# Layer-0 binarisation moved from the Vector engine to the Scalar engine, with paired means, a four-slot row-sum ring and a longer mean lead

A Trainium2 kernel in raw Bass, reviewed for correctness before it was run.

## The reference

~~~python
import numpy as np
import jax
import jax.numpy as jnp
def _softmax(x, axis=-1):
    return jax.nn.softmax(x, axis=axis)
def _gelu(x):
    return jax.nn.gelu(x, approximate=True)
def _silu(x):
    return jax.nn.silu(x)
def _sigmoid(x):
    return jax.nn.sigmoid(x)
def _layernorm(x, axis=-1, eps=1e-5):
    m = jnp.mean(x, axis=axis, keepdims=True)
    v = jnp.var(x, axis=axis, keepdims=True)
    return (x - m) / jnp.sqrt(v + eps)
def _scatter_add(tgt, idx, src, axis=0):
    return tgt.at[idx].add(src)
def _segment_sum(src, seg, n):
    return jax.ops.segment_sum(src, seg, n)
kernel_name = 'mk_conv_preact_d2_conv_nhwc256_b5a441'
def setup_inputs(seed: int = 0):
    np.random.seed(seed)
    _w = jnp.asarray
    def _rec_inputs():
        import jax
        import jax.numpy as jnp
        _gk = jax.random.key(seed)
        x = -8.268e-05 + 0.9999 * jax.random.normal(jax.random.fold_in(_gk, 1), (16, 112, 112, 256), jnp.float32)
        return x
    x = _rec_inputs()
    def _L0_conv_setup():
        import jax, jax.numpy as jnp
        import numpy as np
        @jax.custom_vjp
        def ste_sign(x):
            return jnp.where(x >= 0, jnp.ones((), x.dtype), -jnp.ones((), x.dtype))
        def _ste_fwd(x):
            return (ste_sign(x), x)
        def _ste_bwd(x, g):
            return (g * (jnp.abs(x) <= 1).astype(g.dtype),)
        ste_sign.defvjp(_ste_fwd, _ste_bwd)
        key = jax.random.key(seed)
        k1, k2 = jax.random.split(key)
        x = jax.random.normal(k1, (16, 112, 112, 256), dtype=jnp.float32)
        kernel = jax.random.normal(k2, (3, 3, 256, 1), dtype=jnp.float32) * 0.1
        return {'x': x, 'kernel': kernel}
    _L0_conv_all = _L0_conv_setup()
    _L0_conv_in = {k: v for k, v in _L0_conv_all.items() if k in ('kernel', )}
    del _L0_conv_all
    def _L1_conv_setup():
        import jax, jax.numpy as jnp
        import numpy as np
        @jax.custom_vjp
        def ste_sign(x):
            return jnp.where(x >= 0, jnp.ones((), x.dtype), -jnp.ones((), x.dtype))
        def _ste_fwd(x):
            return (ste_sign(x), x)
        def _ste_bwd(x, g):
            return (g * (jnp.abs(x) <= 1).astype(g.dtype),)
        ste_sign.defvjp(_ste_fwd, _ste_bwd)
        key = jax.random.key(seed)
        k1, k2 = jax.random.split(key)
        x = jax.random.normal(k1, (16, 112, 112, 256), dtype=jnp.float32)
        kernel = jax.random.normal(k2, (3, 3, 256, 1), dtype=jnp.float32) * 0.1
        return {'x': x, 'kernel': kernel}
    _L1_conv_all = _L1_conv_setup()
    _L1_conv_in = {k: v for k, v in _L1_conv_all.items() if k in ('kernel', )}
    del _L1_conv_all
    return {
        "x": x,
        "L0_conv_kernel": _L0_conv_in["kernel"],
        "L1_conv_kernel": _L1_conv_in["kernel"],
    }
def reference(x, L0_conv_kernel, L1_conv_kernel):
    import jax
    import jax.numpy as jnp
    def _L0_conv_ref(x, kernel):
        import jax, jax.numpy as jnp
        import numpy as np
        @jax.custom_vjp
        def ste_sign(x):
            return jnp.where(x >= 0, jnp.ones((), x.dtype), -jnp.ones((), x.dtype))
        def _ste_fwd(x):
            return (ste_sign(x), x)
        def _ste_bwd(x, g):
            return (g * (jnp.abs(x) <= 1).astype(g.dtype),)
        ste_sign.defvjp(_ste_fwd, _ste_bwd)
        xq = ste_sign(x)
        kq = ste_sign(kernel)
        kh, kw, C, mult = kernel.shape
        rhs = kq.reshape(kh, kw, 1, C * mult)
        out = jax.lax.conv_general_dilated(xq, rhs, window_strides=(1, 1), padding='SAME', feature_group_count=C, dimension_numbers=('NHWC', 'HWIO', 'NHWC'))
        return out
    def _L1_conv_ref(x, kernel):
        import jax, jax.numpy as jnp
        import numpy as np
        @jax.custom_vjp
        def ste_sign(x):
            return jnp.where(x >= 0, jnp.ones((), x.dtype), -jnp.ones((), x.dtype))
        def _ste_fwd(x):
            return (ste_sign(x), x)
        def _ste_bwd(x, g):
            return (g * (jnp.abs(x) <= 1).astype(g.dtype),)
        ste_sign.defvjp(_ste_fwd, _ste_bwd)
        xq = ste_sign(x)
        kq = ste_sign(kernel)
        kh, kw, C, mult = kernel.shape
        rhs = kq.reshape(kh, kw, 1, C * mult)
        out = jax.lax.conv_general_dilated(xq, rhs, window_strides=(1, 1), padding='SAME', feature_group_count=C, dimension_numbers=('NHWC', 'HWIO', 'NHWC'))
        return out
    def _gn(v, G=32, eps=1e-5):
        B_, H_, W_, C_ = v.shape
        g = v.reshape(B_, H_, W_, G, C_ // G)
        m = jnp.mean(g, axis=(1, 2, 4), keepdims=True)
        s = jnp.var(g, axis=(1, 2, 4), keepdims=True)
        return ((g - m) / jnp.sqrt(s + eps)).reshape(v.shape)
    def _ln_c(v, eps=1e-6):
        m = jnp.mean(v, axis=-1, keepdims=True)
        s = jnp.var(v, axis=-1, keepdims=True)
        return (v - m) / jnp.sqrt(s + eps)
    def _ln_t(v, eps=1e-5):
        m = jnp.mean(v, axis=-1, keepdims=True)
        s = jnp.var(v, axis=-1, keepdims=True)
        return (v - m) / jnp.sqrt(s + eps)
    def _to_tokens(v):
        B_, H_, W_, C_ = v.shape
        return v.reshape(B_, H_ * W_, C_)
    def _from_tokens(t, like):
        return t.reshape(like.shape)
    x = x + _L0_conv_ref(_gn(x), L0_conv_kernel)
    x = x + _L1_conv_ref(_gn(x), L1_conv_kernel)
    return x
_drawn_inputs = setup_inputs
def setup_inputs(seed=0):
    import zlib
    import numpy as np
    out = dict(_drawn_inputs(seed))
    spreads = {}
    factors = {}
    for name, (base, spread) in spreads.items():
        noise = np.random.default_rng([zlib.crc32(name.encode()), seed]).standard_normal(out[name].shape)
        drawn = base * np.exp(spread * noise) if base else spread * noise
        out[name] = jnp.asarray(drawn.astype(out[name].dtype))
    for name, factor in factors.items():
        out[name] = (out[name] * factor).astype(out[name].dtype)
    return out
~~~

## The kernel before

This version passed the check below.

~~~python
from contextlib import ExitStack
import concourse.bass as bass
from concourse import mybir
ALU = mybir.AluOpType
ACT = mybir.ActivationFunctionType
F32 = mybir.dt.float32
BF16 = mybir.dt.bfloat16
FP8 = mybir.dt.float8e4
U32 = mybir.dt.uint32
N, H, W, C = 16, 112, 112, 256
GROUP = 8
HALVES = 2
CH = C // HALVES
GPU = CH // GROUP
UNITS = HALVES * N
HALF_GROUPS = N * GPU
GROUPS = HALVES * HALF_GROUPS
TAPS = 3
M = 128
PITCH = 113
BANDS = CH * TAPS
GROUP_BANDS = GROUP * TAPS * PITCH
SCRATCH_W = M + BANDS * PITCH + M
COPIES = 16
PC = 128
SLOT = GROUP * PC
PIECES = 4
WP = W // PIECES
BPIECES = 4
BGROUPS = GPU // BPIECES
GUARD = M - PITCH
BPIECE_W = BGROUPS * GROUP_BANDS + GUARD
SUMS = 2
DMA = 16
def band_conv_kernel(nc, x, k0, k1, out):
    band_rows = nc.dram_tensor("band_rows", [2 * HALVES * COPIES, SCRATCH_W], FP8, kind="Internal").ap()
    with ExitStack() as ctx:
        def sb(name, shape, dt):
            return ctx.enter_context(nc.sbuf_tensor(name, shape, dt))
        def pb(name, shape, dt):
            return ctx.enter_context(nc.psum_tensor(name, shape, dt))
        def sem(name):
            return ctx.enter_context(nc.semaphore(name))
        act_x = sb("act_x", [H, 2, W, CH], F32)
        bands = [sb(f"bands{l}", [H, BPIECES * BPIECE_W], FP8) for l in range(2)]
        signs = [sb(f"signs{l}", [H, 2, GROUP, W + 2], BF16) for l in range(2)]
        rowsum = [sb(f"rowsum{l}", [H, SUMS], F32) for l in range(2)]
        averager = sb("averager", [H, M], F32)
        taps = sb("taps", [CH, 2 * HALVES, TAPS * TAPS], F32)
        unread_or_taps = sb("unread_or_taps", [CH, GROUP * W], BF16)
        unread = unread_or_taps[0:H, :].rearrange("h (c w) -> h c w", c=GROUP)
        tap_rows = unread_or_taps[:, :].bitcast(FP8)[:, 0:2 * HALVES * TAPS * PITCH].rearrange(
            "c (s d t) -> c s d t", s=2 * HALVES, d=TAPS)
        zero_rows = sb("zero_rows", [2 * HALVES * COPIES, M], FP8)
        conv_ps = [pb("conv0_ps", [M, 2, GROUP, PC], F32), pb("conv1_ps", [M, 1, GROUP, PC], F32)]
        mean_ps = [pb(f"mean{l}_ps", [M, 512], F32) for l in range(2)]
        taps_loaded = sem("taps_loaded")
        zeros_set = sem("zeros_set")
        taps_signed = sem("taps_signed")
        rows_built = sem("rows_built")
        rows_stored = sem("rows_stored")
        band_loaded = [[sem(f"band{l}_loaded{q}") for q in range(BPIECES)] for l in range(2)]
        constants_set = sem("constants_set")
        loaded = sem("loaded")
        stored = [sem(f"stored{i}") for i in range(PIECES)]
        rowsum_ready = sem("rowsum_ready")
        mean_ready = [sem("mean0_ready"), sem("mean1_ready")]
        sign_ready = [sem("sign0_ready"), sem("sign1_ready")]
        conv_ready = [sem("conv0_ready"), sem("conv1_ready")]
        added = [sem("added0"), sem("added1")]
        by_channel = act_x[:, :, :, :].rearrange("p u w c -> p c (u w)")
        def group_of(g):
            return by_channel[:, bass.ds((g & (GPU - 1)) * GROUP, GROUP),
                              bass.ds((g & (2 * GPU - 1)) // GPU * W, W)]
        block = ctx.enter_context(nc.Block())
        def valid(g):
            return not isinstance(g, int) or 0 <= g < GROUPS
        def later(g, by):
            return not isinstance(g, int) or g >= by
        @block.sync
        def _(sp):
            def piece(dram, half, n, i):
                return dram[n, :, i * WP:(i + 1) * WP, half * CH:(half + 1) * CH]
            def held(u, i):
                return act_x[:, u % 2, i * WP:(i + 1) * WP, :]
            def load(half, n, u, i):
                sp.dma_start(held(u, i), piece(x, half, n, i)).then_inc(loaded, DMA)
            def store(half, n, u, i):
                sp.dma_start(piece(out, half, n, i), held(u, i)).then_inc(stored[i], DMA)
            def turn(half, n, parity, next_half, next_n, nth):
                sp.wait_ge(added[1], (nth + 1) * GPU)
                for i in range(PIECES):
                    store(half, n, parity, i)
                if next_n is None:
                    return
                sp.wait_ge(loaded, (nth + 2) * PIECES * DMA)
                for i in range(PIECES):
                    sp.wait_ge(stored[i], (nth + 1) * DMA)
                    load(next_half, next_n, parity, i)
            for i in range(PIECES):
                load(0, 0, 0, i)
            sp.wait_ge(loaded, PIECES * DMA)
            for i in range(PIECES):
                load(0, 1, 1, i)
            for half in range(HALVES):
                with sp.Fori(0, N // 2 - 1) as pair:
                    for parity in range(2):
                        n = pair * 2 + parity
                        turn(half, n, parity, half, n + 2, n + half * N)
                for parity in range(2):
                    more = half + 1 < HALVES
                    turn(half, N - 2 + parity, parity, half + 1, parity if more else None,
                         half * N + N - 2 + parity)
            for i in range(PIECES):
                sp.wait_ge(stored[i], UNITS * DMA)
        @block.gpsimd
        def _(pool):
            nc.gpsimd.memset(averager[:, :], 1.0 / (H * W * GROUP))
            for l in range(2):
                for edge in (0, W + 1):
                    last = nc.gpsimd.memset(signs[l][:, :, :, edge:edge + 1], 0.0)
            last.then_inc(constants_set, 1)
            for l, k in enumerate((k0, k1)):
                pool.dma_start(taps[:, l * HALVES:(l + 1) * HALVES, :],
                               k.rearrange("(h c) t -> c h t", h=HALVES)).then_inc(taps_loaded, DMA)
            pool.wait_ge(zeros_set, 2)
            pool.dma_start(band_rows[:, 0:M], zero_rows[:, :]).then_inc(rows_stored, DMA)
            pool.dma_start(band_rows[:, SCRATCH_W - M:], zero_rows[:, :]).then_inc(rows_stored, DMA)
            pool.wait_ge(rows_built, TAPS)
            for s in range(2 * HALVES):
                pool.dma_start(
                    band_rows[s * COPIES:(s + 1) * COPIES, M:M + BANDS * PITCH].rearrange("r (c t) -> c r t", c=CH),
                    tap_rows[:, s:s + 1, :, :].rearrange("c s d t -> c s (d t)").to_broadcast(
                        [CH, COPIES, TAPS * PITCH])).then_inc(rows_stored, DMA)
            pool.wait_ge(rows_stored, (2 + 2 * HALVES) * DMA)
            def load_bands(l, half, q):
                row = l * HALVES + half
                for h in range(0, H, COPIES):
                    start = row * COPIES * SCRATCH_W + M + 1 - h + q * BGROUPS * GROUP_BANDS
                    src = bass.AP(band_rows.tensor, start, [[SCRATCH_W - 1, COPIES], [1, BPIECE_W]])
                    pool.dma_start(bands[l][h:h + COPIES, q * BPIECE_W:(q + 1) * BPIECE_W],
                                   src).then_inc(band_loaded[l][q], DMA)
            for q in range(BPIECES):
                for l in range(2):
                    load_bands(l, 0, q)
            for half in range(1, HALVES):
                before = half * HALF_GROUPS - GPU
                for q in range(BPIECES):
                    for l in range(2):
                        pool.wait_ge(conv_ready[l], before + (q + 1) * BGROUPS)
                        load_bands(l, half, q)
        @block.scalar
        def _(act):
            act.wait_ge(rows_stored, (2 + 2 * HALVES) * DMA)
            def sum_rows(g, slot):
                act.wait_ge(loaded, (g // GPU + 1) * PIECES * DMA)
                if not isinstance(g, int):
                    act.wait_ge(mean_ready[0], g - (SUMS - 1))
                if later(g, 1):
                    act.wait_ge(rowsum_ready, g)
                nc.scalar.activation(unread, group_of(g), ACT.Copy,
                                     accum_out=rowsum[0][:, slot:slot + 1]).then_inc(rowsum_ready, 1)
            for g in range(SUMS):
                sum_rows(g, g)
            with act.Fori(SUMS, GROUPS, SUMS) as g0:
                for slot in range(SUMS):
                    sum_rows(g0 + slot, slot)
        def steps(eng, step, per_turn):
            first = 2
            last = GROUPS - 2 - (GROUPS - 2 - first) % per_turn
            for t in range(-2, first):
                step(t, t % per_turn)
            with eng.Fori(0, (last - first) // per_turn) as turn:
                for i in range(first, first + per_turn):
                    step(turn * per_turn + i, i % per_turn)
            for t in range(last, GROUPS + 2):
                step(t, t % per_turn)
        @block.vector
        def _(dve):
            nc.vector.memset(zero_rows[:, :], 0.0).then_inc(zeros_set, 1)
            nc.vector.memset(tap_rows[:, :, :, :], 0.0).then_inc(zeros_set, 1)
            dve.wait_ge(taps_loaded, 2 * DMA)
            nc.vector.tensor_scalar(taps[:, :, :], taps[:, :, :], 0.0, 0.5,
                                    ALU.is_ge, ALU.subtract).then_inc(taps_signed, 1)
            dve.wait_ge(taps_signed, 1)
            dve.wait_ge(zeros_set, 2)
            for dy in range(TAPS):
                nc.vector.tensor_scalar(tap_rows[:, :, :, TAPS - 1 - dy], taps[:, :, dy * TAPS:(dy + 1) * TAPS],
                                        4.0, None, ALU.mult, saturate=False).then_inc(rows_built, 1)
            dve.wait_ge(constants_set, 1)
            def sign(l, g, parity):
                dve.wait_ge(mean_ready[l], g + 1)
                if later(g, 2):
                    dve.wait_ge(conv_ready[l], g - 1)
                nc.vector.tensor_scalar(signs[l][:, parity, :, 1:W + 1], group_of(g), mean_ps[l][0:H, 0:1], 0.5,
                                        ALU.is_ge, ALU.subtract).then_inc(sign_ready[l], 1)
            def add(l, g, parity, slot):
                dve.wait_ge(conv_ready[l], g + 1)
                here = group_of(g)
                if l == 0:
                    nc.vector.scalar_tensor_tensor(here, conv_ps[0][0:H, parity, :, 0:W], 0.0, here,
                                                   ALU.add, ALU.add,
                                                   accum_out=rowsum[1][:, slot:slot + 1]).then_inc(added[0], 1)
                else:
                    nc.vector.tensor_tensor(here, conv_ps[1][0:H, 0, :, 0:W], here, ALU.add).then_inc(added[1], 1)
            def step(t, parity):
                if valid(t + 1):
                    sign(0, t + 1, 1 - parity)
                if valid(t):
                    add(0, t, parity, parity)
                if valid(t - 1):
                    sign(1, t - 1, 1 - parity)
                if valid(t - 2):
                    add(1, t - 2, parity, None)
            steps(dve, step, 2)
        @block.tensor
        def _(pe):
            pe.wait_ge(constants_set, 1)
            def mean(l, g, slot):
                pe.wait_ge(rowsum_ready if l == 0 else added[0], g + 1)
                if later(g, 1):
                    pe.wait_ge(sign_ready[l], g)
                nc.tensor.matmul(mean_ps[l][:, 0:1], averager[:, :], rowsum[l][:, slot:slot + 1],
                                 start=True, stop=True).then_inc(mean_ready[l], 1)
            def conv_waits(l, g, gi):
                q, in_piece = divmod(gi, BGROUPS)
                if in_piece == 0:
                    pe.wait_ge(band_loaded[l][q], (g // HALF_GROUPS + 1) * (H // COPIES) * DMA)
                slots = 2 - l
                if later(g, slots):
                    pe.wait_ge(added[l], g - slots + 1)
                pe.wait_ge(sign_ready[l], g + 1)
            def conv(l, gi):
                q, in_piece = divmod(gi, BGROUPS)
                slots = 2 - l
                for c in range(GROUP):
                    for dx in range(TAPS):
                        at = q * BPIECE_W + ((in_piece * GROUP + c) * TAPS + dx) * PITCH
                        last = nc.tensor.matmul(
                            conv_ps[l][:, gi % slots, c, 0:W],
                            bands[l][:, at:at + M],
                            signs[l][:, gi % 2, c, dx:dx + W],
                            start=(dx == 0), stop=(dx == TAPS - 1))
                last.then_inc(conv_ready[l], 1)
            def step(t, i):
                if valid(t - 2):
                    conv_waits(1, t - 2, (i - 2) % GPU)
                if valid(t - 1):
                    mean(1, t - 1, (i - 1) % 2)
                if valid(t - 2):
                    conv(1, (i - 2) % GPU)
                if valid(t + 1):
                    conv_waits(0, t + 1, (i + 1) % GPU)
                if valid(t + 2):
                    mean(0, t + 2, i % 2)
                if valid(t + 1):
                    conv(0, (i + 1) % GPU)
            steps(pe, step, GPU)
_INS = ["x", "L0_conv_kernel", "L1_conv_kernel"]
_OUTS = [((N, H, W, C), "float32")]
def kernel(**inputs):
    import numpy as _np
    import concourse.bacc as _bacc
    from concourse import mybir as _mybir
    from concourse.bass_utils import run_bass_kernel_spmd as _run
    nc = _bacc.Bacc("TRN2", target_bir_lowering=False, num_devices=1)
    arrays, args = {}, []
    for name in _INS:
        a = _np.asarray(inputs[name])
        if name != "x":
            a = a.reshape(TAPS * TAPS, C).T
        a = _np.ascontiguousarray(a)
        arrays[f"in_{name}_dram"] = a
        args.append(nc.dram_tensor(f"in_{name}_dram", a.shape, _mybir.dt.from_np(a.dtype), kind="ExternalInput").ap())
    for i, (shape, dtype) in enumerate(_OUTS):
        dt = _mybir.dt.from_np(_np.dtype(dtype))
        args.append(nc.dram_tensor(f"out_{i}_dram", shape, dt, kind="ExternalOutput").ap())
    band_conv_kernel(nc, *args)
    r = _run(nc, [arrays], core_ids=[0])
    return r.results[0]["out_0_dram"]
~~~

## The change

The change takes the layer-0 sign step off VectorE and runs it on ScalarE as two Sign activations. The first takes the sign of x minus the group mean, and the second maps a zero to +1 through Sign(2s+1). Means are evacuated from PSUM in negated pairs, so that they can serve as activation biases. TensorE computes the layer-0 means four groups ahead, over a four-column row-sum ring. Layer-0 signs are now ±1 instead of ±0.5, so the layer-0 taps are scaled by 2 instead of 4.

~~~diff
--- before.py
+++ after.py
@@ -29,9 +29,10 @@
 BPIECES = 4
 BGROUPS = GPU // BPIECES
 GUARD = M - PITCH
 BPIECE_W = BGROUPS * GROUP_BANDS + GUARD
-SUMS = 2
+SUMS = (4, 2)
+LEAD = 4
 DMA = 16
 def band_conv_kernel(nc, x, k0, k1, out):
     band_rows = nc.dram_tensor("band_rows", [2 * HALVES * COPIES, SCRATCH_W], FP8, kind="Internal").ap()
     with ExitStack() as ctx:
@@ -43,9 +44,11 @@
             return ctx.enter_context(nc.semaphore(name))
         act_x = sb("act_x", [H, 2, W, CH], F32)
         bands = [sb(f"bands{l}", [H, BPIECES * BPIECE_W], FP8) for l in range(2)]
         signs = [sb(f"signs{l}", [H, 2, GROUP, W + 2], BF16) for l in range(2)]
-        rowsum = [sb(f"rowsum{l}", [H, SUMS], F32) for l in range(2)]
+        rowsum = [sb(f"rowsum{l}", [H, SUMS[l]], F32) for l in range(2)]
+        minus_mean = sb("minus_mean", [H, SUMS[0]], F32)
+        ones = sb("ones", [H, 1], F32)
         averager = sb("averager", [H, M], F32)
         taps = sb("taps", [CH, 2 * HALVES, TAPS * TAPS], F32)
         unread_or_taps = sb("unread_or_taps", [CH, GROUP * W], BF16)
         unread = unread_or_taps[0:H, :].rearrange("h (c w) -> h c w", c=GROUP)
@@ -64,8 +67,10 @@
         loaded = sem("loaded")
         stored = [sem(f"stored{i}") for i in range(PIECES)]
         rowsum_ready = sem("rowsum_ready")
         mean_ready = [sem("mean0_ready"), sem("mean1_ready")]
+        means_taken = sem("means_taken")
+        compared = sem("compared")
         sign_ready = [sem("sign0_ready"), sem("sign1_ready")]
         conv_ready = [sem("conv0_ready"), sem("conv1_ready")]
         added = [sem("added0"), sem("added1")]
         by_channel = act_x[:, :, :, :].rearrange("p u w c -> p c (u w)")
@@ -114,8 +119,9 @@
             for i in range(PIECES):
                 sp.wait_ge(stored[i], UNITS * DMA)
         @block.gpsimd
         def _(pool):
+            nc.gpsimd.memset(ones[:, :], 1.0)
             nc.gpsimd.memset(averager[:, :], 1.0 / (H * W * GROUP))
             for l in range(2):
                 for edge in (0, W + 1):
                     last = nc.gpsimd.memset(signs[l][:, :, :, edge:edge + 1], 0.0)
@@ -125,9 +131,9 @@
                                k.rearrange("(h c) t -> c h t", h=HALVES)).then_inc(taps_loaded, DMA)
             pool.wait_ge(zeros_set, 2)
             pool.dma_start(band_rows[:, 0:M], zero_rows[:, :]).then_inc(rows_stored, DMA)
             pool.dma_start(band_rows[:, SCRATCH_W - M:], zero_rows[:, :]).then_inc(rows_stored, DMA)
-            pool.wait_ge(rows_built, TAPS)
+            pool.wait_ge(rows_built, 2 * TAPS)
             for s in range(2 * HALVES):
                 pool.dma_start(
                     band_rows[s * COPIES:(s + 1) * COPIES, M:M + BANDS * PITCH].rearrange("r (c t) -> c r t", c=CH),
                     tap_rows[:, s:s + 1, :, :].rearrange("c s d t -> c s (d t)").to_broadcast(
@@ -153,23 +159,50 @@
         def _(act):
             act.wait_ge(rows_stored, (2 + 2 * HALVES) * DMA)
             def sum_rows(g, slot):
                 act.wait_ge(loaded, (g // GPU + 1) * PIECES * DMA)
-                if not isinstance(g, int):
-                    act.wait_ge(mean_ready[0], g - (SUMS - 1))
                 if later(g, 1):
                     act.wait_ge(rowsum_ready, g)
                 nc.scalar.activation(unread, group_of(g), ACT.Copy,
                                      accum_out=rowsum[0][:, slot:slot + 1]).then_inc(rowsum_ready, 1)
-            for g in range(SUMS):
+            def take_means(pair, slot):
+                act.wait_ge(mean_ready[0], pair * 2 + 2)
+                nc.scalar.activation(minus_mean[:, slot:slot + 2], mean_ps[0][0:H, 0:2], ACT.Copy,
+                                     scale=-1.0).then_inc(means_taken, 1)
+            def compare(g, slot):
+                act.wait_ge(means_taken, g // 2 + 1)
+                if later(g, 2):
+                    act.wait_ge(conv_ready[0], g - 1)
+                nc.scalar.activation(signs[0][:, slot % 2, :, 1:W + 1], group_of(g), ACT.Sign,
+                                     bias=minus_mean[:, slot:slot + 1]).then_inc(compared, 1)
+            def zero_counts_as_positive(g, slot):
+                act.wait_ge(compared, g + 1)
+                s = signs[0][:, slot % 2, :, 1:W + 1]
+                nc.scalar.activation(s, s, ACT.Sign, scale=2.0, bias=ones[:, 0:1]).then_inc(sign_ready[0], 1)
+            def four(g, more):
+                for i in range(0, 4, 2):
+                    take_means((g + i) // 2, i)
+                    if later(g + i, 1):
+                        zero_counts_as_positive(g + i - 1, (i - 1) % 4)
+                    compare(g + i, i)
+                    if more:
+                        sum_rows(g + i + 4, i)
+                    zero_counts_as_positive(g + i, i)
+                    compare(g + i + 1, i + 1)
+                    if more:
+                        sum_rows(g + i + 5, i + 1)
+            for g in range(4):
                 sum_rows(g, g)
-            with act.Fori(SUMS, GROUPS, SUMS) as g0:
-                for slot in range(SUMS):
-                    sum_rows(g0 + slot, slot)
+            act.wait_ge(constants_set, 1)
+            four(0, True)
+            with act.Fori(1, GROUPS // 4 - 1) as turn:
+                four(turn * 4, True)
+            four(GROUPS - 4, False)
+            zero_counts_as_positive(GROUPS - 1, 3)
         def steps(eng, step, per_turn):
             first = 2
-            last = GROUPS - 2 - (GROUPS - 2 - first) % per_turn
-            for t in range(-2, first):
+            last = GROUPS - LEAD - (GROUPS - LEAD - first) % per_turn
+            for t in range(-LEAD, first):
                 step(t, t % per_turn)
             with eng.Fori(0, (last - first) // per_turn) as turn:
                 for i in range(first, first + per_turn):
                     step(turn * per_turn + i, i % per_turn)
@@ -184,17 +217,20 @@
                                     ALU.is_ge, ALU.subtract).then_inc(taps_signed, 1)
             dve.wait_ge(taps_signed, 1)
             dve.wait_ge(zeros_set, 2)
             for dy in range(TAPS):
-                nc.vector.tensor_scalar(tap_rows[:, :, :, TAPS - 1 - dy], taps[:, :, dy * TAPS:(dy + 1) * TAPS],
-                                        4.0, None, ALU.mult, saturate=False).then_inc(rows_built, 1)
+                for l in range(2):
+                    of = slice(l * HALVES, (l + 1) * HALVES)
+                    nc.vector.tensor_scalar(
+                        tap_rows[:, of, :, TAPS - 1 - dy], taps[:, of, dy * TAPS:(dy + 1) * TAPS],
+                        (2.0, 4.0)[l], None, ALU.mult, saturate=False).then_inc(rows_built, 1)
             dve.wait_ge(constants_set, 1)
-            def sign(l, g, parity):
-                dve.wait_ge(mean_ready[l], g + 1)
+            def sign(g, parity):
+                dve.wait_ge(mean_ready[1], g + 1)
                 if later(g, 2):
-                    dve.wait_ge(conv_ready[l], g - 1)
-                nc.vector.tensor_scalar(signs[l][:, parity, :, 1:W + 1], group_of(g), mean_ps[l][0:H, 0:1], 0.5,
-                                        ALU.is_ge, ALU.subtract).then_inc(sign_ready[l], 1)
+                    dve.wait_ge(conv_ready[1], g - 1)
+                nc.vector.tensor_scalar(signs[1][:, parity, :, 1:W + 1], group_of(g), mean_ps[1][0:H, 0:1], 0.5,
+                                        ALU.is_ge, ALU.subtract).then_inc(sign_ready[1], 1)
             def add(l, g, parity, slot):
                 dve.wait_ge(conv_ready[l], g + 1)
                 here = group_of(g)
                 if l == 0:
@@ -203,25 +239,26 @@
                                                    accum_out=rowsum[1][:, slot:slot + 1]).then_inc(added[0], 1)
                 else:
                     nc.vector.tensor_tensor(here, conv_ps[1][0:H, 0, :, 0:W], here, ALU.add).then_inc(added[1], 1)
             def step(t, parity):
-                if valid(t + 1):
-                    sign(0, t + 1, 1 - parity)
                 if valid(t):
                     add(0, t, parity, parity)
                 if valid(t - 1):
-                    sign(1, t - 1, 1 - parity)
+                    sign(t - 1, 1 - parity)
                 if valid(t - 2):
                     add(1, t - 2, parity, None)
             steps(dve, step, 2)
         @block.tensor
         def _(pe):
             pe.wait_ge(constants_set, 1)
             def mean(l, g, slot):
                 pe.wait_ge(rowsum_ready if l == 0 else added[0], g + 1)
-                if later(g, 1):
-                    pe.wait_ge(sign_ready[l], g)
-                nc.tensor.matmul(mean_ps[l][:, 0:1], averager[:, :], rowsum[l][:, slot:slot + 1],
+                if l == 0 and later(g, 2):
+                    pe.wait_ge(means_taken, g // 2)
+                if l == 1 and later(g, 1):
+                    pe.wait_ge(sign_ready[1], g)
+                to = 0 if l == 1 else slot % 2
+                nc.tensor.matmul(mean_ps[l][:, to:to + 1], averager[:, :], rowsum[l][:, slot:slot + 1],
                                  start=True, stop=True).then_inc(mean_ready[l], 1)
             def conv_waits(l, g, gi):
                 q, in_piece = divmod(gi, BGROUPS)
                 if in_piece == 0:
@@ -250,10 +287,10 @@
                 if valid(t - 2):
                     conv(1, (i - 2) % GPU)
                 if valid(t + 1):
                     conv_waits(0, t + 1, (i + 1) % GPU)
-                if valid(t + 2):
-                    mean(0, t + 2, i % 2)
+                if valid(t + LEAD):
+                    mean(0, t + LEAD, (i + LEAD) % SUMS[0])
                 if valid(t + 1):
                     conv(0, (i + 1) % GPU)
             steps(pe, step, GPU)
 _INS = ["x", "L0_conv_kernel", "L1_conv_kernel"]
~~~

## The check

The check is the build for the chip, then a run in the instruction-level simulator with its race detector on. The run must end, and the outputs must be finite and agree with the reference within bounds. The ways it can end:

A. it passes
B. a data race: two accesses to the same memory (SBUF, PSUM or DRAM) that nothing orders, a PSUM bank conflict among them
C. a semaphore race: a wait that different increments can meet, or an increment or clear that is not ordered with a wait and can change what the wait sees
D. deadlock or hang: instructions wait on each other for ever, whether the build finds the cycle, the simulator stops, or the run times out
E. NaN or inf turns up in an output or on the way
F. wrong values: finite, but they differ from the reference by more than the check allows
G. a read of memory that was never written or still holds another tile's data, or an access out of bounds
H. the build refuses the kernel: no space, an operand or instruction that the hardware rules do not allow, or a check of the builder such as low-precision accumulation
I. the chip stops the program with an error

## The review, before the run

**Mean bank, layer 0.** PE writes columns `slot % 2` of `mean_ps[0]` and ACT reads columns 0:2 in `take_means`.
- ACT waits `mean_ready[0] >= pair*2+2`, so both columns are written.
- PE waits `means_taken >= g // 2` before group g, so pair k−1 has been read before pair k is written. The bank is never touched by both engines at once.
- `start=True` on the odd column clears the bank's written-bits but not column 0's data, as the Trainium skill's PSUM page states. The convolution already relies on this with four channels per bank.

**`rowsum[0]`, four columns.** `sum_rows(g+4)` overwrites the column that `mean(0, g)` read. The explicit wait is gone, but `take_means` for g's pair precedes it and covers that mean. For example, `sum_rows(5, 1)` follows `mean_ready[0] >= 2`. PE's `(i + LEAD) % 4` equals g mod 4, which is ACT's slot.

**`minus_mean`, same-engine reuse.**
- Slots 0:2 are rewritten at the head of `four(g)`. Their readers are `compare(g-4)` and `compare(g-3)`, and `zero_counts_as_positive(g-2)` has already waited `compared >= g-1`.
- Slots 2:4 follow `zero_counts_as_positive(g-1)`, which waits `compared >= g`.
- Each compare waits `means_taken >= g // 2 + 1` for the write.

**`signs[0]`.**
- `compare(g)` waits `conv_ready[0] >= g-1`, so the last reader of that parity is done. The earlier ACT write is ordered through the same chain.
- The in-place second pass waits `compared >= g+1`.
- PE starts on `sign_ready[0] >= g+1`, which only the second pass increments.
- Edge zeros and `ones` are covered by `constants_set`, the cover `averager` already used.

**`act_x`.** `add(0,g)` overwrites the group only after conv(0,g). That conv follows the second pass, hence compare, and also the mean that consumed the row sum. The reload of a slot stays behind `added[1]`. `unread` is still serialised by `rowsum_ready >= g`.

**Deadlock, the least trusted place.** PE step t needs `zero_counts_as_positive(t+1)`, `sum_rows(t+4)` and `means_taken >= (t+4)//2`. Write g = t+1.
- For odd g, ACT reaches that zero pass only after taking pair {g+1, g+2}. This needs mean(0,g+2), which is PE step g−2 = t−1, already done.
- For even g it needs mean(0,g+1), at step t−2 or earlier, and conv(0,g−2), at step t−2.
- `sum_rows(g+3)` comes just after `compare(g-1)`, ahead of that zero pass.
- At start, mean 0 and 1 run at t=−4 and −3. Mean 2 waits for pair 0. Mean 3 sits behind `zero_counts_as_positive(0)`, which ACT issues before `take_means(1)`.
- Loading unit u needs `add(1, 16u−17)`, at step 16u−15, while the lead first blocks PE at step 16u−5 or so. No cycle is found.

**Trip counts.**
- PE: `last` = 508 − 506%16 = 498, 31 turns cover t=2..497, and the tail runs to 513.
- DVE: `last` = 508, 253 turns.
- ACT: `four(0)`, turns 1..126, `four(508, False)`, then the pass for 511. This gives 512 sums, compares and passes, and 256 pair reads.
- `rows_built` gets 6 increments and the wait is `2 * TAPS` = 6.

**VectorE without layer-0 sign.** `rowsum[1]` reuse by `add(0,t)` follows `sign(t-2)`, which waited for mean(1,t−2). The other layer-1 waits are unchanged.

**Numerics.** Negating the mean is exact. Sign(x − mean) gives −1, 0 or 1, and Sign(2s+1) maps these to −1, 1, 1, which matches `>=`. Taps are ±0.5·2 = ±1 against ±1 signs. Layer 1 keeps ±0.5 and ±2. `of` selects the layer rows that `load_bands` uses.

**Space and build.** SBUF grows by 28 bytes before padding, to about 211.5 kB of roughly 213 kB. PSUM stays at eight banks. Remaining doubt: Copy with `scale=-1.0`, and the table set chosen for Sign and Copy in the loop.

A 87%, B 4%, C 1%, D 3%, E 0.5%, F 2%, G 0.5%, H 1.5%, I 0.5%

Forecast: A

## The result

The version passed the check.

## Why

The run shows that the build, the race detector and the comparison all passed. The reasons below come from reading the code. No variant of the new version was run, so every slip named here is not run.

**Liveness between ScalarE and TensorE.** This is the tightest place. In code order, `four(g)` issues `take_means` for pair {g, g+1} before `zero_counts_as_positive(g - 1)`. In a PE step, `conv_waits(0, t + 1, ...)` comes before `mean(0, t + LEAD, ...)`.
- With `LEAD = 4`, mean(0, g+1) belongs to step g−3, which first waits for the zero pass of g−2. ScalarE issued that pass earlier, so the wait can be met.
- With a lead of 3 it would belong to step g−2, behind a wait for the zero pass of g−1. ScalarE issues that pass only after `take_means`, so the two engines would wait on each other. The slack is one step.

**Loads.** `sum_rows(16u)` needs unit u, and it stands ahead of the zero pass of 16u−4. PE therefore stops no earlier than step 16u−5, after conv(1, 16u−8) has been issued. Of the compute work, the load waits directly only for add(1, 16u−17).

**Mean bank of layer 0.** `act.wait_ge(mean_ready[0], pair * 2 + 2)` makes ScalarE wait for both columns. `pe.wait_ge(means_taken, g // 2)` keeps PE out of the bank until the previous pair has been read. A wait of `pair * 2 + 1` would let ScalarE read while PE writes the odd column of that bank. The second column's `start=True` leaves the first column's data in place: the Trainium skill's "PSUM — Partial Sum Buffer" says that only the written-bits are cleared.

**Row sums.** The old wait on `mean_ready[0]` inside `sum_rows` is gone. It is not needed, because `sum_rows(g + 4)` follows the `take_means` of g's pair, which waits for mean(0, g). PE's slot `(i + LEAD) % SUMS[0]` equals g mod 4, the column that ScalarE wrote.

**Same-engine chains on ScalarE.** `minus_mean` is read only after `act.wait_ge(means_taken, g // 2 + 1)`. The in-place second pass waits on `compared`, and it alone increments `sign_ready[0]`. Had `compare` incremented `sign_ready[0]`, PE could have read signs that the second pass was still rewriting. `compare(g)` waits for `conv_ready[0]` at g−1, so conv(0, g−2) has finished with that parity.

**Tap rows.** Six instructions now increment `rows_built`, and Pool waits for `2 * TAPS`, which is 6. Leaving the wait at 3 would let the stores read `tap_rows` while VectorE was still writing them.

**Numbers.** The second pass maps −1, 0 and 1 to −1, 1 and 1. Layer 0 multiplies ±1 signs by ±0.5·2 taps, and layer 1 keeps ±0.5 and ±2. Every product of a sign and a tap is ±1.

**Not settled.** The pass does not show whether any input equals its mean exactly, so the zero case may never have been exercised. It measures no speed, and it does not show how far other leads or ring sizes would hold.

## On a chip

A simulator pass leaves open whether the chip's Sign table returns exactly 0 at ±0. The Trainium skill's "ScalarE activation tables: per-element evaluation and per-set limits" says only that such inputs take the function's special results, without giving Sign's. Which table set serves Sign and Copy inside the loop, and whether it is reloaded there, is not shown either.

## The review in hindsight

The forecast was right. The deciding step was the deadlock section. It placed the zero pass of group t+1 on ScalarE, found the mean it depends on in an earlier PE step, and treated odd groups, even groups and the start separately. The load bound, 16u−15 against 16u−5, closed another possible cycle.

Replacing the deleted `mean_ready[0]` wait by the one in `take_means` was also decisive, since a dropped wait is the most suspicious line in the diff. The review backed it with a concrete case, `sum_rows(5, 1)` after `mean_ready[0] >= 2`.

One thing stayed implicit. The review says the needed mean is "already done" at step t−1, but does not say that `conv_waits(0, t + 1, ...)` stands before that mean within a PE step. That order leaves one step of slack and makes a lead of 3 a cycle. The numerics part covered the zero case by algebra, which is sound if Sign returns 0 at 0. It did not ask whether the inputs would reach that case.

## What to carry to other kernels

When work moves to another engine and a wait disappears, find the remaining wait that implies it and check it with real group numbers. When a producer is made to run ahead, write down each engine's issue order within a step and count the slack, because a wait placed before the producing instruction uses up part of the lead. Read-after-write chains within VectorE or ScalarE still need a wait or an explicit drain: the Trainium skill's "VectorE: DVE Perf Modes" reports stale reads between consecutive operations without a semaphore, including a ScalarE accumulator output used as the next operation's scale.
